# A change to a kernel

A Trainium2 kernel in raw Bass. Each change is traced through the code before it is run; then its result is given, and at the end why.

## The inputs

From the reference program:

~~~python
kernel_name = 'mk_flamingo_gated_d2_seqx_r8_7ef913'
~~~

The reference program's inputs, by name, type and shape:

~~~text
x: float32 [8, 256, 128]
ctx_768: float32 [8, 512, 96]
g_xattn: float32 [2]
g_ffn: float32 [2]
L0_xattn_Wq: float32 [128, 512]
L0_xattn_Wk: float32 [96, 512]
L0_xattn_Wv: float32 [96, 512]
L0_xattn_Wo: float32 [512, 128]
L0_xattn_bo: float32 [128]
L0_ffn_W_qkv: float32 [128, 384]
L0_ffn_b_qkv: float32 [384]
L0_ffn_W_gate: float32 [128, 8]
L0_ffn_b_gate: float32 [8]
L0_ffn_W_experts: float32 [8, 128, 128]
L0_ffn_b_experts: float32 [8, 128]
L1_xattn_Wq: float32 [128, 128]
L1_xattn_bq: float32 [128]
L1_xattn_Wkv: float32 [96, 256]
L1_xattn_bkv: float32 [256]
L1_xattn_Wo: float32 [128, 128]
L1_xattn_bo: float32 [128]
L1_ffn_router_w: float32 [8, 128]
L1_ffn_expert_weights: float32 [8, 128, 128]
~~~

## The kernel

This version passes the check below. Parts that the changes do not touch are left out, as marked.

~~~python
from contextlib import ExitStack
import numpy as np
import concourse.bass as bass
from concourse import mybir
ALU = mybir.AluOpType
ACT = mybir.ActivationFunctionType
AX = mybir.AxisListType
F32 = mybir.dt.float32
BF16 = mybir.dt.bfloat16
U32 = mybir.dt.uint32
P = 128
BATCH, SEQ, KV, CD = 8, 256, 512, 96
QT = SEQ // P
XH, XD = 8, 64
H8, D8 = 16, 8
NPAIR = H8 // 2
NE = 8
KROWS = 6 * D8
MROWS = KROWS + 2
EPS = 1e-5
KEYS = {"F": SEQ, "B": KV}
SLOTS = {"X": 4, "F": 4, "B": 7}
BANKS = 8
HOP, OUT, LAND = .07, .18, 2.0
class Plan:
    def __init__(self):
        self.jobs, self.line, self.wide, self.drain = {}, {}, {}, {}
    def job(self, engine, s, name, b, k, busy, *after):
        key = engine, s, name, b, k
        before = self.line.get((engine, s, name))
        self.jobs[key] = busy, after + ((before,) if before else ())
        self.line[engine, s, name] = key
    def fill(self, engine, wide, s, name, b, k, busy, drain, pe=(), own=()):
        self.wide[s, name, b, k] = wide
        self.drain[s, name, b, k] = engine
        self.job("PE", s, name, b, k, busy, *pe)
        self.job(engine, s, name, b, k, drain, ("PE", s, name, b, k), *own)
def plan_norm(p, s, b, source, last_use):
    p.job("DVE", s, "ls", b, 0, 1.1, source, ("DVE", s, "xh", b - 1, 0))
    p.job("POOL", s, "rs", b, 0, 1.0, ("DVE", s, "ls", b, 0))
    p.job("DVE", s, "xh", b, 0, .85, ("POOL", s, "rs", b, 0), ("PE", s, "ln", b - 1, 0))
    p.fill("DVE", 0, s, "ln", b, 0, .25, .43, [("DVE", s, "xh", b, 0)], last_use)
# ... lines 43 to 70 left out
def plan_gate(p, s, b, busy):
    p.fill("DVE", 0, s, "gate", b, 0, .25, .85, [("DVE", s, "ln", b, 0)], [("DVE", s, "gx", b - 1, len(busy) - 1)])
    p.job("ACT", s, "gx", b, 0, .25, ("DVE", s, "gate", b, 0))
    for k, us in enumerate(busy):
        p.job("DVE", s, "gx", b, k, us, ("ACT", s, "gx", b, 0), ("DVE", s, "moe", b - 1, 3), ("POOL", s, "fin", b - 1, 0))
def plan_moe(p, s, b, last, old):
    for k in range(4):
        freed = "POOL", s, "moe", b - (k < 2), (k - 2) % 4
        p.fill("DVE", 0, s, "moe", b, k, .9, .69, [("DVE", s, "ln", b, 0)], [("DVE", s, "gx", b, last), freed])
        p.job("POOL", s, "moe", b, k, 1.65 if k % 2 else 1.2, ("DVE", s, "moe", b, k))
    p.job("POOL", s, "fin", b, 0, 1.7, ("POOL", s, "moe", b, 3), old)
def plan_stack(p, s, b, busy, writes, source, old):
    p.job("DVE", s, "sp", b, 0, busy, source)
    p.job("SP", s, "sw", b, 0, .4 * writes, ("DVE", s, "sp", b, 0), ("SP", s, "sr", b - 1, 0))
    p.job("SP", s, "sr", b, 0, 2.8 if s == "F" else 1.4, ("SP", s, "sw", b, 0), old)
def plan_attend(p, s, b, stacked, v, units, old):
    n = KEYS[s] // P
    maxima = H8 * n // 4
    for k in range(maxima):
        p.fill("DVE", 1, s, "mx8", b, k, .35, 1.25, stacked, [("DVE", s, "mT8", b - 1, 0)])
    p.fill("DVE", 0, s, "mT8", b, 0, .25, .85, [("DVE", s, "mx8", b, maxima - 1)], [("SP", s, "mw", b - 1, 0)])
    p.job("SP", s, "mw", b, 0, .35, ("DVE", s, "mT8", b, 0), ("SP", s, "mr", b - 1, 0))
    p.job("SP", s, "mr", b, 0, 1.25, ("SP", s, "mw", b, 0), ("PE", s, "e8", b - 1, units - 1))
    for k in range(units):
        g = units * b + k - SLOTS[s]
        p.fill("ACT", 1, s, "e8", b, k, .4, 1.03, [("SP", s, "mr", b, 0)], [("PE", s, "pv8", g // units, g % units // n)])
    for k in range(4):
        p.fill("ACT", 0, s, "pv8", b, k, .6 * n, .39, [("ACT", s, "e8", b, n * (k + 1) - 1), v], [("PE", s, "oT", b - 1, 1)])
    for k in range(QT):
        p.fill("DVE", 0, s, "oT", b, k, .5, .95 if s == "F" else .58, [("ACT", s, "pv8", b, 3)], old)
def plan_f(p, b):
    plan_norm(p, "F", b, ("DVE", "X", "out", b, 0), [("PE", "F", "moe", b - 1, 3)])
    p.fill("ACT", 0, "F", "qk", b, 0, 1.0, 1.95, [("DVE", "F", "ln", b, 0)], [("SP", "F", "sw", b - 1, 0)])
    plan_gate(p, "F", b, (1.2, .9, 1.1))
    plan_stack(p, "F", b, 1.85, 6, ("ACT", "F", "qk", b, 0), ("PE", "F", "e8", b - 1, NPAIR - 1))
    p.fill("DVE", 0, "F", "v8", b, 0, .5, .43, [("DVE", "F", "ln", b, 0)], [("PE", "F", "pv8", b - 1, 3)])
    plan_moe(p, "F", b, 2, ("DVE", "F", "oT", b - 1, 1))
    p.fill("DVE", 0, "F", "wT", b, 0, .25, .4, [("DVE", "F", "gx", b, 2)])
    p.fill("DVE", 0, "F", "wb", b, 0, .45, .49, [("DVE", "F", "wT", b, 0)], [("POOL", "F", "fin", b, 0)])
    plan_attend(p, "F", b, [("SP", "F", "sr", b, 0)], ("DVE", "F", "v8", b, 0), NPAIR,
                [("DVE", "F", "wb", b, 0), ("POOL", "B", "xb", b - 1, 0), ("DVE", "B", "xh", b - 1, 0)])
def plan_k(p, b):
    p.job("SP", "K", "ctx", b, 0, .4, ("PE", "K", "kk", b - 1, 0), ("PE", "K", "vv", b - 1, 1))
    p.fill("ACT", 0, "K", "kk", b, 0, 1.0, 1.4, [("SP", "K", "ctx", b, 0)], [("SP", "K", "sw", b - 1, 0)])
    plan_stack(p, "K", b, 1.85, 3, ("ACT", "K", "kk", b, 0), ("PE", "B", "e8", b - 1, 2 * NPAIR - 1))
    for k in range(2):
        p.fill("DVE", 0, "K", "vv", b, k, .5, .43, [("SP", "K", "ctx", b, 0)], [("PE", "B", "pv8", b - 1, 3)])
def plan_b(p, b):
    plan_norm(p, "B", b, ("DVE", "F", "oT", b, 1), [("PE", "B", "qk", b - 1, 0)])
    p.job("POOL", "B", "xb", b, 0, .75, ("DVE", "F", "oT", b, 1), ("DVE", "B", "out8", b - 1, 0))
    p.fill("DVE", 0, "B", "qk", b, 0, .5, 1.0, [("DVE", "B", "ln", b, 0)], [("SP", "B", "sw", b - 1, 0)])
    plan_stack(p, "B", b, 1.35, 3, ("DVE", "B", "qk", b, 0), ("PE", "B", "e8", b - 1, 2 * NPAIR - 1))
    plan_attend(p, "B", b, [("SP", "K", "sr", b, 0), ("SP", "B", "sr", b, 0)], ("DVE", "K", "vv", b, 1), 2 * NPAIR,
                [("DVE", "B", "aT", b - 1, 0)])
    p.fill("DVE", 0, "B", "aT", b, 0, .25, .43, [("DVE", "B", "oT", b, 1)], [("DVE", "B", "out8", b - 1, 0)])
    p.fill("DVE", 0, "B", "out8", b, 0, .5, .49, [("DVE", "B", "aT", b, 0)], [("POOL", "B", "xb", b, 0), ("POOL", "C", "fin", b - 1, 0)])
def plan_c(p, b):
    plan_norm(p, "C", b, ("DVE", "B", "out8", b, 0), [("PE", "C", "moe", b - 1, 3)])
    plan_gate(p, "C", b, (1.2, .9, .9, 1.6))
    plan_moe(p, "C", b, 3, ("SP", "C", "out", b - 1, 0))
    p.job("SP", "C", "out", b, 0, .43, ("POOL", "C", "fin", b, 0))
def longest_ways(jobs):
    later = {key: [] for key in jobs}
    for key, (_, after) in jobs.items():
        for a in after:
# ... lines 136 to 147 left out
def slack(key):
    return OUT if key[0] == "PE" else LAND if key[0] == "SP" else 0.
def free_banks(wide, bank_free, now):
    if wide:
        i = min(range(0, BANKS, 2), key=lambda i: (max(now, bank_free[i], bank_free[i + 1]), -bank_free[i] - bank_free[i + 1]))
        return max(bank_free[i], bank_free[i + 1]), (i, i + 1)
    i = min(range(BANKS), key=lambda i: (max(now, bank_free[i]), -bank_free[i ^ 1], i))
    return bank_free[i], (i,)
def schedule():
# ... lines 157 to 168 left out
    over, before, order = {}, {}, {e: [] for e in free}
    for _ in range(len(jobs)):
# ... lines 171 to 187 left out
        e, fill = key[0], key[1:]
# ... lines 189 to 201 left out
        for a in later[key]:
            left[a] -= 1
            at[a] = max(at[a], over[key] + HOP * (a[0] != e))
            if left[a] == 0:
                could[a[0]].append(a)
    return order, bank_of, before, p.drain, over
ORDER, BANK, FORMER, DRAIN, OVER = schedule()
FULL_AT, DONE_AT = {}, {}
for n, fill in enumerate(ORDER["PE"]):
    FULL_AT[fill] = n + 1
for e in ("ACT", "DVE"):
    for fill in ORDER[e]:
        if DRAIN.get(fill) == e:
            DONE_AT[fill] = 1 + sum(DRAIN[other] == e for other in DONE_AT)
COUNTS = {
    "X": dict(xin=16, ctx=16, mv=1, rstd=1, xh=1, xb=1, ctb=1, mw=16, mr=16, psum=XH, pch=XH, vch=XH // 2 + 1),
    "F": dict(mv=1, rstd=1, xh=1, split=1, sw=6 * 16, sr=4 * 16, lg=1, eg=1, w=1, used=4, fin=1, mw=16, mr=32,
              xm=2, pch=8, vch=14),
    "K": dict(ctx=16, split=1, sw=3 * 16, sr=2 * 16, vch=2),
    "B": dict(mv=1, rstd=1, xh=1, xb=1, split=1, sw=3 * 16, sr=2 * 16, mw=16, mr=32, pch=1, vch=6),
    "C": dict(mv=1, rstd=1, xh=1, lg=1, eg=1, w=1, used=4, fin=1, out=16, pch=8, vch=15),
}
class Waiter:
    def __init__(self, engine):
        self.engine, self.passed = engine, {}
    def wait_ge(self, sem, value):
        if value > self.passed.get(sem.name, 0):
            self.passed[sem.name] = value
            self.engine.wait_ge(sem, value)
def build(nc, a, out):
    ctx = ExitStack()
    with ctx:
        def sb(name, shape, dt=F32):
            return ctx.enter_context(nc.sbuf_tensor(name, shape, dt))
        def dram(name, shape, dt):
            return nc.dram_tensor(name, shape, dt, kind="Internal").ap()
        def sem(name):
            return ctx.enter_context(nc.semaphore(name))
# ... lines 240 to 249 left out
        wk8 = {"F": sb("wk8F", [P, P]), "B": sb("wk8B", [CD, P])}
        wv8 = {"F": sb("wv8F", [P, P]), "B": sb("wv8B", [CD, P])}
# ... lines 252 to 257 left out
        be = sb("be", [NE, P])
        nhalf = sb("nhalf", [P, QT])
        wg["C"], we["C"] = wg["B"], we["B"]
        def per(streams, name, shape, dt=F32):
            return {s: sb(name + s, shape, dt) for s in streams}
        xin = sb("xin", [P, QT, P])
        x1 = {"F": sb("x1", [P, QT, P]), "C": sb("x3", [P, QT, P])}
# ... lines 265 to 267 left out
        xb = per("XB", "xb", [P, QT, P])
        st6 = per("XFBC", "st6", [P, QT, 6])
        mv = per("XFBC", "mv", [P, QT, 2])
        ve = per("XFBC", "ve", [P, QT])
        rstd = per("XFBC", "rstd", [P, QT])
        xh = per("XFBC", "xh", [P, QT, P])
# ... lines 274 to 288 left out
        qk = {s: sb("qk" + s, [P, width[s]]) for s in "FKB"}
        parts = {s: sb("parts" + s, [P, 3, width[s]], BF16) for s in "FKB"}
        q8 = {s: sb("q8" + s, [P, NPAIR, SEQ], BF16) for s in "FB"}
        k8 = {s: sb("k8" + s, [P, NPAIR, KEYS[s]], BF16) for s in "FB"}
        v8 = {s: sb("v8" + s, [P, KEYS[s] // P, H8, 32]) for s in "FB"}
        mx8 = per("FB", "mx8", [P, QT, H8])
# ... lines 295 to 299 left out
        lg = per("FC", "lg", [P, QT, NE])
        nm = per("FC", "nm", [P, QT])
        eg = per("FC", "eg", [P, QT, NE])
# ... lines 303 to 316 left out
        fin = per("FC", "fin", [P, QT, P])
        mrow_d = dram("mrow_d", [XH, SEQ], F32)
        q_d = {s: dram("q_d" + s, [6, P, SEQ], BF16) for s in "FB"}
        k_d = {"F": dram("k_dF", [6, P, SEQ], BF16), "K": dram("k_dK", [6, P, KV], BF16)}
        m2_d = {s: dram("m2_d" + s, [2, H8, SEQ], BF16) for s in "FB"}
        psum = ctx.enter_context(nc.psum_tensor("psum", [P, BANKS, 512], F32))
        full = sem("full")
        done = {"ACT": sem("act_done"), "DVE": sem("dve_done")}
        S = {s: {n: sem(n + s) for n in COUNTS[s]} for s in COUNTS}
        w_first, w_loaded, c_set, tanh_done, bias_done = sem("w_first"), sem("w_loaded"), sem("c_set"), sem("tanh_done"), sem("bias_done")
        fold_ps, fold_ev = sem("fold_ps"), sem("fold_ev")
        def bank(s, name, b, k):
            i = BANK[s, name, b, k]
            wide = name in ("qp", "vp", "e", "e8", "mx", "mx8")
            return psum[:, i:i + 1 + wide, :].rearrange("p o n -> p (o n)")
        def is_full(s, name, b, k=0):
            return full, FULL_AT.get((s, name, b, k), 0)
        def is_done(s, name, b, k=0):
            fill = s, name, b, k
            return done[DRAIN[fill]] if fill in DRAIN else full, DONE_AT.get(fill, 0)
        def up_to(s, n, b, k):
            return S[s][n], b * COUNTS[s][n] + k
        def after(s, n, b):
            return S[s][n], (b + 1) * COUNTS[s][n]
# ... lines 341 to 354 left out
        W_FIRST, W_LOADS = 16 * len(first), 16 * len(loads)
        MEMSETS = 7
        FIRST_STAGES = "X"
        @block.sync
        def _(engine):
            sp = Waiter(engine)
            def load_x(b):
                sp.wait_ge(*after("X", "xh", b - 1))
                sp.wait_ge(*after("X", "xb", b - 1))
                engine.dma_start(xin[:], a["x"][b:b + 1].rearrange("o (t p) n -> p (o t) n", p=P)).then_inc(S["X"]["xin"], 16)
            def load_ctx(s, b):
                if s == "X":
                    sp.wait_ge(*after("X", "ctb", b - 1))
                    sp.wait_ge(*is_full("X", "vp", b - 1, 1))
                    sp.wait_ge(*is_full("X", "e", b - 1, XH - 1))
                else:
                    sp.wait_ge(*is_full("K", "kk", b - 1))
                    sp.wait_ge(*is_full("K", "vv", b - 1, 1))
                engine.dma_start(cT[s][0:CD], a["ctxT"][b:b + 1].rearrange("o c t -> (o c) t")).then_inc(S[s]["ctx"], 16)
            def store_parts(s, b):
                sp.wait_ge(*after(s, "split", b))
                sp.wait_ge(*after(s, "sr", b - 1))
                if s != "K":
                    for j, n in ((0, 3), (3, 2), (5, 1)):
                        engine.dma_start(q_d[s][j:j + n].rearrange("t p n -> p t n"), parts[s][:, 0:n, 0:SEQ]).then_inc(S[s]["sw"], 16)
                if s != "B":
                    k0, keys = (SEQ, SEQ) if s == "F" else (0, KV)
                    for t, (j, n) in enumerate(((0, 3), (3, 2), (5, 1))):
                        engine.dma_start(k_d[s][j:j + n].rearrange("t p n -> p t n"),
                                         parts[s][:, t:t + 1, k0:k0 + keys].broadcast_to([P, n, keys])).then_inc(S[s]["sw"], 16)
            def load_parts(s, b):
                sp.wait_ge(*after(s, "sw", b))
                to = "F" if s == "F" else "B"
                sp.wait_ge(*is_full(to, "e8", b - 1, NPAIR * KEYS[to] // SEQ - 1))
                for i in range(2):
                    r = 64 * i
                    if s != "K":
                        engine.dma_start(q8[s][r:r + KROWS], q_d[s].rearrange("j (d p i) n -> i (j d) p n", i=2, p=NPAIR)[i])\
                            .then_inc(S[s]["sr"], 16)
                    if s != "B":
                        engine.dma_start(k8[to][r:r + KROWS], k_d[s].rearrange("j (d p i) n -> i (j d) p n", i=2, p=NPAIR)[i])\
                            .then_inc(S[s]["sr"], 16)
            load_x(0)
            for dst, src in first:
                engine.dma_start(dst, src).then_inc(w_first, 16)
            sp.wait_ge(c_set, 1)
            load_ctx("X", 0)
            for dst, src in loads:
                engine.dma_start(dst, src).then_inc(w_loaded, 16)
            sp.wait_ge(c_set, MEMSETS)
            for s, name, b, k in ORDER["SP"]:
                if name == "xin" and b > 0:
                    load_x(b)
                elif name == "ctx" and (s, b) != ("X", 0):
                    load_ctx(s, b)
                elif name == "sw":
                    store_parts(s, b)
                elif name == "sr":
                    load_parts(s, b)
                elif (s, name) == ("X", "mw"):
                    sp.wait_ge(*is_done("X", "mT", b))
                    sp.wait_ge(*after("X", "mr", b - 1))
                    engine.dma_start(mrow_d, mrow[:]).then_inc(S["X"]["mw"], 16)
                elif (s, name) == ("X", "mr"):
                    sp.wait_ge(*after("X", "mw", b))
                    sp.wait_ge(*is_full("X", "e", b - 1, XH - 1))
                    engine.dma_start(qA[CD:CD + 1], mrow_d.rearrange("(o h) n -> o h n", o=1)).then_inc(S["X"]["mr"], 16)
                elif name == "mw":
                    sp.wait_ge(*is_done(s, "mT8", b))
                    sp.wait_ge(*after(s, "mr", b - 1))
                    engine.dma_start(m2_d[s].rearrange("t h n -> h t n"), m2[s][:]).then_inc(S[s]["mw"], 16)
                elif name == "mr":
                    sp.wait_ge(*after(s, "mw", b))
                    sp.wait_ge(*is_full(s, "e8", b - 1, NPAIR * KEYS[s] // SEQ - 1))
                    for i in range(2):
                        engine.dma_start(q8[s][64 * i + KROWS:64 * i + MROWS],
                                         m2_d[s].rearrange("t (p i) n -> i t p n", i=2)[i]).then_inc(S[s]["mr"], 16)
                elif name == "out":
                    sp.wait_ge(*after("C", "fin", b))
                    engine.dma_start(out[b:b + 1].rearrange("o (t p) n -> p (o t) n", p=P), fin["C"][:]).then_inc(S["C"]["out"], 16)
            sp.wait_ge(*after("C", "out", BATCH - 1))
        @block.tensor
        def _(engine):
            pe, mm, transpose = Waiter(engine), nc.tensor.matmul, nc.tensor.transpose
            pe.wait_ge(w_first, W_FIRST)
            for h in range(XH):
                fold = mm(psum[:, h // 4, (h % 4) * P:(h % 4) * P + CD], wqT[:, h, :], wkT[:, h, :], start=True, stop=True)
            fold.then_inc(fold_ps, 1)
            pe.wait_ge(fold_ev, 2)
            for s, name, b, k in ORDER["PE"]:
# ... lines 445 to 451 left out
                if name == "ln":
                    pe.wait_ge(*after(s, "xh", b))
                    for t in range(QT):
                        last = transpose(ps[:, t * P:(t + 1) * P], xh[s][:, t, :], ident[:])
# ... lines 456 to 459 left out
                elif name == "vp":
                    pe.wait_ge(*after("X", "ctx", b))
                    for j in range(2):
                        c = 2 * k + j
# ... lines 464 to 473 left out
                elif name == "e":
                    pe.wait_ge(*after("X", "mr", b))
                    pe.wait_ge(*is_done("X", "qp", b, k // 4))
                    for c in range(KV // P):
                        last = mm(ps[:, c * SEQ:(c + 1) * SEQ], cT["X"][:, c * P:(c + 1) * P], qA[:, k, :], start=True, stop=True)
                elif name == "pv":
                    pe.wait_ge(*is_done("X", "e", b, 2 * k + 1))
                    pe.wait_ge(*is_done("X", "vp", b, 1))
                    for c in range(KV // P):
                        for i in range(2):
                            h = 2 * k + i
                            mm(ps[64 * i:64 * i + 64, 0:SEQ], vX[:, c, h * XD:(h + 1) * XD],
                               prob[s][h % SLOTS[s]][:, c * SEQ:(c + 1) * SEQ], start=(c == 0), stop=(c == KV // P - 1))
                    pe.wait_ge(*up_to("X", "psum", b, 2 * k + 2))
                    for i in range(2):
                        last = mm(ps[64 * i:64 * i + 64, SEQ:2 * SEQ], ones[:], psum_k[(2 * k + i) % 4][:], start=True, stop=True)
# ... lines 490 to 501 left out
                elif name == "kk":
                    pe.wait_ge(*after("K", "ctx", b))
                    last = mm(ps[:, 0:KV], wk8["B"][:], cT["K"][0:CD, :], start=True, stop=True)
                elif name in ("v8", "vv"):
                    if s == "F":
                        pe.wait_ge(*is_done("F", "ln", b))
                    else:
                        pe.wait_ge(*after("K", "ctx", b))
                    for j in range(2):
                        c = 2 * k + j
                        tok = xT["F"][:, c * P:(c + 1) * P] if s == "F" else cT["K"][0:CD, c * P:(c + 1) * P]
                        last = mm(ps[:, j * P:(j + 1) * P], tok, wv8["F" if s == "F" else "B"][:], start=True, stop=True)
                elif name == "gate":
                    pe.wait_ge(*is_done(s, "ln", b))
                    for t in range(QT):
                        last = mm(ps[:, t * NE:(t + 1) * NE], xT[s][:, t * P:(t + 1) * P], wg[s][:], start=True, stop=True)
                elif name == "moe":
                    t, f = divmod(k, 2)
                    pe.wait_ge(*is_done(s, "ln", b))
                    last = mm(ps, xT[s][:, t * P:(t + 1) * P], we[s][:, f * 512:(f + 1) * 512], start=True, stop=True)
                elif name == "mx8":
                    pe.wait_ge(*after(s, "sr", b))
                    if s == "F":
                        for t in range(QT):
                            for i in range(2):
                                o = 2 * SEQ * i + SEQ * t
                                last = mm(ps[:, o:o + SEQ], q8[s][64 * i:64 * i + KROWS, k, t * P:(t + 1) * P],
                                          k8[s][64 * i:64 * i + KROWS, k, :], start=True, stop=True)
                    else:
                        pe.wait_ge(*after("K", "sr", b))
                        p, t = divmod(k, QT)
                        for i in range(2):
                            last = mm(ps[:, KV * i:KV * (i + 1)], q8[s][64 * i:64 * i + KROWS, p, t * P:(t + 1) * P],
                                      k8[s][64 * i:64 * i + KROWS, p, :], start=True, stop=True)
                elif name == "mT8":
                    pe.wait_ge(*is_done(s, "mx8", b, NPAIR * KEYS[s] // SEQ - 1))
                    for t in range(QT):
                        last = transpose(ps[0:H8, t * P:(t + 1) * P], mx8[s][:, t, :], ident[:])
                elif name == "wT":
                    pe.wait_ge(*after(s, "w", b))
                    for t in range(QT):
                        last = transpose(ps[0:NE, t * P:(t + 1) * P], w[s][:, t, :], ident[:])
                elif name == "wb":
                    pe.wait_ge(*is_done("F", "wT", b))
                    for t in range(QT):
                        last = mm(ps[:, t * P:(t + 1) * P], wT[:, t * P:(t + 1) * P], be[:], start=True, stop=True)
                elif name == "e8":
                    pe.wait_ge(*after(s, "mr", b))
                    p, c0 = (k, 0) if s == "F" else (k // 2, 2 * (k % 2))
                    for c in range(2):
# ... lines 552 to 555 left out
                elif name == "pv8":
                    n = KEYS[s] // P
                    pe.wait_ge(*is_done(s, "e8", b, n * (k + 1) - 1))
                    pe.wait_ge(*(is_done("F", "v8", b) if s == "F" else is_done("K", "vv", b, 1)))
                    for c in range(n):
                        for i in range(4):
# ... lines 562 to 580 left out
        def _(engine):
# ... lines 582 to 588 left out
            for s, name, b, k in ORDER["ACT"]:
                if s not in FIRST_STAGES:
                    act.wait_ge(w_loaded, W_LOADS)
                if name == "gx":
                    act.wait_ge(*after(s, "lg", b))
                    nc.scalar.activation(eg[s][:], lg[s][:], ACT.Exp).then_inc(S[s]["eg"], 1)
                    continue
                if name == "cb":
                    act.wait_ge(*after("X", "ctx", b))
                    act.wait_ge(*is_full("X", "mx", b - 1, XH - 1))
                    nc.scalar.activation(cTb[:], cT["X"][0:CD, :], ACT.Copy).then_inc(S["X"]["ctb"], 1)
# ... lines 600 to 616 left out
                elif name in ("qk", "kk"):
                    act.wait_ge(*after(s, "sw", b - 1))
                    for n, j in ((SEQ, 0), (SEQ, 1)) if s == "F" else ((KV, 1),):
                        at = slice(j * SEQ, j * SEQ + n) if s == "F" else slice(0, n)
# ... lines 621 to 624 left out
                elif name == "e8":
                    units = NPAIR * KEYS[s] // SEQ
                    g = units * b + k - SLOTS[s]
                    act.wait_ge(*is_full(s, "pv8", g // units, g % units // (KEYS[s] // P)))
                    nc.scalar.activation(prob[s][(units * b + k) % SLOTS[s]][:], ps, ACT.Exp, scale=float(D8) ** -0.5).then_inc(done["ACT"], 1)
                elif name == "pv8":
                    act.wait_ge(*is_full(s, "oT", b - 1, 1))
                    nc.scalar.activation(oU[s][:, k, :], ps[:, 0:SEQ], ACT.Copy).then_inc(done["ACT"], 1)
        @block.vector
        def _(engine):
            dve = Waiter(engine)
            links = {s: 0 for s in COUNTS}
            def link(s, ins):
                links[s] += 1
                ins.then_inc(S[s]["vch"], 1)
                dve.wait_ge(S[s]["vch"], links[s])
            def row(t):
                return t.rearrange("p (t o) -> p t o", o=1).broadcast_to([P, QT, NE])
            def gate_weights(s, b, k):
                if k == 0:
                    dve.wait_ge(*after(s, "eg", b))
                    link(s, nc.vector.tensor_reduce(sg[s][:], eg[s][:], AX.X, ALU.add))
                    link(s, nc.vector.reciprocal(sg[s][:], sg[s][:]))
# ... lines 648 to 665 left out
                else:
                    dve.wait_ge(*after("C", "fin", b - 1))
                    link(s, nc.vector.tensor_tensor(w[s][:], w0[s][:], w1[s][:], ALU.add))
                    link(s, nc.vector.tensor_reduce(ts[:], w[s][:], AX.X, ALU.add))
# ... lines 670 to 672 left out
                    link(s, nc.vector.tensor_tensor(wp[:], w[s][:], pr[s][:], ALU.mult))
                    nc.vector.tensor_reduce(cb[:], wp[:], AX.X, ALU.add).then_inc(S[s]["w"], 1)
            for s, name, b, k in ORDER["DVE"]:
                if s not in FIRST_STAGES:
                    dve.wait_ge(w_loaded, W_LOADS)
                    dve.wait_ge(c_set, MEMSETS)
                if name == "ls":
# ... lines 680 to 691 left out
                    for t in range(QT):
                        last = nc.vector.bn_aggr(mv[s][:, t, :], st6[s][:, t, :])
                    last.then_inc(S[s]["mv"], 1)
                    continue
                if name == "xh":
                    dve.wait_ge(*after(s, "rstd", b))
                    dve.wait_ge(*is_full(s, "ln", b - 1))
                    for t in range(QT):
                        last = nc.vector.tensor_scalar(xh[s][:, t, :], source[s][:, t, :], mv[s][:, t, 0:1], rstd[s][:, t:t + 1],
                                                       ALU.subtract, ALU.mult)
                    last.then_inc(S[s]["xh"], 1)
                    continue
                if name == "sp":
                    dve.wait_ge(*is_done(s, "kk" if s == "K" else "qk", b))
                    link(s, nc.vector.tensor_tensor(qk[s][:], qk[s][:], parts[s][:, 0, :], ALU.subtract))
                    link(s, nc.vector.tensor_copy(parts[s][:, 1, :], qk[s][:]))
                    nc.vector.tensor_tensor(parts[s][:, 2, :], qk[s][:], parts[s][:, 1, :], ALU.subtract).then_inc(S[s]["split"], 1)
                    continue
                if name == "gx":
# ... lines 711 to 716 left out
                if name == "ln":
                    if s == "X":
                        dve.wait_ge(*is_full("X", "qp", b - 1, 1))
                    else:
                        dve.wait_ge(*is_full(s, "qk" if s == "B" else "moe", b - 1, 0 if s == "B" else 3))
                        if s == "F":
                            dve.wait_ge(*is_full("F", "qk", b - 1))
                            dve.wait_ge(*is_full("F", "v8", b - 1))
                    nc.vector.tensor_copy(xT[s][:], ps[:, 0:SEQ]).then_inc(drained, 1)
                elif name == "qk":
                    dve.wait_ge(*after("B", "sw", b - 1))
                    nc.vector.tensor_scalar(parts[s][:, 0, :], ps[:, 0:SEQ], bq8[s][:, 0:1], None, ALU.add)
                    nc.vector.tensor_scalar(qk[s][:], ps[:, 0:SEQ], bq8[s][:, 0:1], None, ALU.add).then_inc(drained, 1)
                elif name == "mx":
                    dve.wait_ge(*is_full("X", "mT", b - 1))
                    nc.vector.tensor_reduce(mxA[:, :, k], ps.rearrange("p (t n) -> p t n", t=QT), AX.X, ALU.max,
                                            negate=True).then_inc(drained, 1)
                elif name == "mT":
                    dve.wait_ge(*after("X", "mw", b - 1))
                    nc.vector.tensor_copy(mrow[:], ps[0:XH, 0:SEQ]).then_inc(drained, 1)
                elif name == "pv":
# ... lines 738 to 741 left out
                elif name in ("out", "out8"):
                    dve.wait_ge(*after(s, "xb", b))
                    dve.wait_ge(*after("F" if s == "X" else "C", "fin", b - 1))
                    dve.wait_ge(*after("F" if s == "X" else "C", "xh", b - 1))
                    nc.vector.scalar_tensor_tensor(out=x1["F" if s == "X" else "C"][:], in0=tiles,
                                                   scalar=gates[:, 0:1] if s == "X" else gates[:, 1:2], in1=xb[s][:],
                                                   op0=ALU.mult, op1=ALU.add).then_inc(drained, 1)
                elif name == "wb":
                    dve.wait_ge(*after("F", "fin", b))
                    nc.vector.scalar_tensor_tensor(out=fin[s][:], in0=tiles, scalar=gates[:, 2:3], in1=fin[s][:],
                                                   op0=ALU.mult, op1=ALU.add).then_inc(drained, 1)
                elif name == "oT":
# ... lines 754 to 760 left out
                    if s == "F":
                        dve.wait_ge(*is_done("F", "oT", b, k))
                        dve.wait_ge(*is_done("F", "wb", b))
                        dve.wait_ge(*after("B", "xb", b - 1))
                        dve.wait_ge(*after("B", "xh", b - 1))
                        nc.vector.scalar_tensor_tensor(out=xmid[:, k, :], in0=att[s][:, k, :], scalar=gates[:, 2:3],
                                                       in1=fin["F"][:, k, :], op0=ALU.mult, op1=ALU.add).then_inc(S["F"]["xm"], 1)
                elif name == "aT":
                    dve.wait_ge(*is_full("B", "out8", b - 1))
                    nc.vector.tensor_copy(attT[:], ps[:, 0:SEQ]).then_inc(drained, 1)
                elif name in ("v8", "vv"):
                    to = "F" if s == "F" else "B"
                    dve.wait_ge(*is_full(to, "pv8", b - 1, 3))
                    nc.vector.tensor_tensor(
                        v8[to][:, 2 * k:2 * k + 2, :, 0:D8],
# ... lines 776 to 778 left out
                elif name == "gate":
# ... lines 780 to 787 left out
                    link(s, nc.vector.tensor_reduce(nm[s][:], lg[s][:], AX.X, ALU.max, negate=True))
                    nc.vector.tensor_tensor(lg[s][:], lg[s][:], row(nm[s][:]), ALU.add).then_inc(S[s]["lg"], 1)
                elif name == "wT":
                    dve.wait_ge(*is_full("F", "wb", b - 1))
                    nc.vector.tensor_copy(wT[:], ps[0:NE, 0:SEQ]).then_inc(drained, 1)
                elif name == "moe":
                    t, f = divmod(k, 2)
                    dve.wait_ge(*after(s, "w", b))
                    dve.wait_ge(*up_to(s, "used", b, k - 1))
                    nc.vector.tensor_tensor(
                        prod[s][k % 2][:].rearrange("p (e n) -> p e n", e=4), ps.rearrange("p (e n) -> p e n", e=4),
                        w[s][:, t, 4 * f:4 * f + 4].rearrange("p (e o) -> p e o", o=1).broadcast_to([P, 4, P]),
                        ALU.mult).then_inc(drained, 1)
                elif name == "mx8":
                    dve.wait_ge(*is_full(s, "mT8", b - 1))
                    if s == "F":
                        nc.vector.tensor_reduce(mx8[s][:, :, 2 * k:2 * k + 2].rearrange("p t i -> p i t"),
                                                ps.rearrange("p (i t n) -> p i t n", i=2, t=QT), AX.X, ALU.max,
                                                negate=True).then_inc(drained, 1)
                    else:
                        p, t = divmod(k, QT)
                        nc.vector.tensor_reduce(mx8[s][:, t, 2 * p:2 * p + 2], ps.rearrange("p (i n) -> p i n", i=2), AX.X, ALU.max,
                                                negate=True).then_inc(drained, 1)
                elif name == "mT8":
                    dve.wait_ge(*after(s, "mw", b - 1))
                    link(s, nc.vector.tensor_copy(m2[s][:, 0, :], ps[0:H8, 0:SEQ]))
                    nc.vector.tensor_tensor(m2[s][:, 1, :], ps[0:H8, 0:SEQ], m2[s][:, 0, :], ALU.subtract).then_inc(drained, 1)
        @block.gpsimd
        def _(engine):
            pool = Waiter(engine)
            links = {s: 0 for s in COUNTS}
            def link(s, ins):
                links[s] += 1
                ins.then_inc(S[s]["pch"], 1)
                pool.wait_ge(S[s]["pch"], links[s])
            for tile in (cT["X"], ones, cT["K"], k8["F"], k8["B"], v8["F"], v8["B"]):
                engine.memset(tile[:], 1.0).then_inc(c_set, 1)
# ... lines 825 to 830 left out
            for s, name, b, k in ORDER["POOL"]:
                if name == "rs":
                    pool.wait_ge(*after(s, "mv", b))
                    if s in "XFBC":
                        link("X", engine.tensor_scalar(ve[s][:], mv[s][:, :, 1], EPS, None, ALU.add))
                    engine.tensor_tensor(rstd[s][:], ve[s][:], nhalf[:], ALU.pow).then_inc(S[s]["rstd"], 1)
                elif name == "xb":
                    if s == "X":
# ... lines 839 to 843 left out
                    engine.tensor_tensor(xb[s][:], source[s][:], bo[s][:].rearrange("p (o n) -> p o n", o=1)
                                         .broadcast_to([P, QT, P]), ALU.add).then_inc(S[s]["xb"], 1)
                elif name == "e":
                    pool.wait_ge(*is_done("X", "e", b, k))
                    g = XH * b + k - 4
                    pool.wait_ge(*is_full("X", "pv", g // XH, g % XH // 2))
                    pool.wait_ge(*up_to("X", "psum", b, k))
                    p = prob[s][k % SLOTS[s]]
                    link("X", engine.tensor_tensor(half[:], p[:, 0:2 * SEQ], p[:, 2 * SEQ:], ALU.add))
                    engine.tensor_tensor(psum_k[k % 4][:], half[:, 0:SEQ], half[:, SEQ:], ALU.add).then_inc(S["X"]["psum"], 1)
                elif name == "moe":
# ... lines 855 to 857 left out
                    link("X", engine.tensor_tensor(pr_[:, 0:2 * P], pr_[:, 0:2 * P], pr_[:, 2 * P:], ALU.add))
                    if f == 0:
                        engine.tensor_tensor(acc[s][:, t, :], pr_[:, 0:P], pr_[:, P:2 * P], ALU.add).then_inc(S[s]["used"], 1)
                    else:
                        link("X", engine.tensor_tensor(pr_[:, 0:P], pr_[:, 0:P], pr_[:, P:2 * P], ALU.add))
                        pool.wait_ge(*up_to(s, "used", b, k))
                        engine.tensor_tensor(acc[s][:, t, :], acc[s][:, t, :], pr_[:, 0:P], ALU.add).then_inc(S[s]["used"], 1)
                elif name == "fin":
                    pool.wait_ge(*after(s, "used", b))
                    pool.wait_ge(*after(s, "w", b))
                    if s == "F":
                        link("X", engine.tensor_scalar(acc[s][:], acc[s][:], gates[:, 2:3], None, ALU.mult))
                        pool.wait_ge(*after("F", "xm", b - 1))
                    else:
                        for t in range(QT):
                            last = engine.tensor_scalar(acc[s][:, t, :], acc[s][:, t, :], cb[:, t:t + 1], gates[:, 3:4],
                                                        ALU.add, ALU.mult)
                        link("X", last)
                        pool.wait_ge(*after("C", "out", b - 1))
                    engine.tensor_tensor(fin[s][:], acc[s][:], x1[s][:], ALU.add).then_inc(S[s]["fin"], 1)
def kernel(**inputs):
    import concourse.bacc as bacc
    from concourse.bass_utils import run_bass_kernel_spmd
    g = {k: np.asarray(v) for k, v in inputs.items()}
    def dh(m):
        return m.reshape(m.shape[:-1] + (H8, D8)).swapaxes(-1, -2).reshape(m.shape)
    wqkv, bqkv = g["L0_ffn_W_qkv"], g["L0_ffn_b_qkv"]
    wkv, bkv = g["L1_xattn_Wkv"], g["L1_xattn_bkv"]
    arrays = {
        "x": g["x"], "ctxT": g["ctx_768"].transpose(0, 2, 1), "g_xattn": g["g_xattn"], "g_ffn": g["g_ffn"],
        "ident": np.eye(P, dtype=np.float32),
        "iota": np.tile(np.arange(NE, dtype=np.float32), (P, 1)),
        "wqT": g["L0_xattn_Wq"].reshape(P, XH, XD).transpose(2, 1, 0),
        "wkT": g["L0_xattn_Wk"].reshape(CD, XH, XD).transpose(2, 1, 0),
        "wvx": g["L0_xattn_Wv"], "wox": g["L0_xattn_Wo"].reshape(XH // 2, P, P).transpose(1, 0, 2),
        "boX": g["L0_xattn_bo"], "boB": g["L1_xattn_bo"],
        "wq8F": dh(wqkv[:, :P]), "wk8F": dh(wqkv[:, P:2 * P]), "wv8F": wqkv[:, 2 * P:],
        "bq8F": dh(bqkv[:2 * P].reshape(2, P)).T, "bv8F": bqkv[2 * P:],
        "wq8B": dh(g["L1_xattn_Wq"]), "wk8B": dh(wkv[:, :P]), "wv8B": wkv[:, P:],
        "bq8B": np.stack([dh(g["L1_xattn_bq"]), dh(bkv[:P])], axis=1), "bv8B": bkv[P:],
# ... lines 898 to 903 left out
    handles = {k[3:]: nc.dram_tensor(k, v.shape, mybir.dt.from_np(v.dtype), kind="ExternalInput").ap()
               for k, v in arrays.items()}
    out = nc.dram_tensor("out", (BATCH, SEQ, P), F32, kind="ExternalOutput").ap()
# ... lines 907 to 910 left out
~~~

## The check

Each version is built for the chip and then run in the instruction-level simulator with its race detector on. The run must end, and the outputs must be finite and agree with the reference within bounds. A version can fail by a data race, a semaphore race, a deadlock, NaN or inf, wrong values, a read of memory that it has not written, or a refusal by the build. The simulator fills memory that was never written with NaN and refuses most reads of bytes that still belong to an earlier tile.

## Change 1, to the kernel above

~~~diff
--- before.py
+++ after.py
@@ -81,13 +81,14 @@
     p.job("POOL", s, "fin", b, 0, 1.7, ("POOL", s, "moe", b, 3), old)
 def plan_stack(p, s, b, busy, writes, source, old):
     p.job("DVE", s, "sp", b, 0, busy, source)
-    p.job("SP", s, "sw", b, 0, .4 * writes, ("DVE", s, "sp", b, 0), ("SP", s, "sr", b - 1, 0))
-    p.job("SP", s, "sr", b, 0, 2.8 if s == "F" else 1.4, ("SP", s, "sw", b, 0), old)
+    p.job("SP", s, "sw", b, 0, .4 * writes, ("DVE", s, "sp", b, 0), ("SP", s, "sr", b - 1, 1))
+    for k in range(2):
+        p.job("SP", s, "sr", b, k, 2.6 if s == "F" else 1.3, ("SP", s, "sw", b, 0), ("PE", *old, b - 1, (4 if s == "F" else 8) * k + 3 + 4 * (s != "F")))
 def plan_attend(p, s, b, stacked, v, units, old):
     n = KEYS[s] // P
     maxima = H8 * n // 4
     for k in range(maxima):
-        p.fill("DVE", 1, s, "mx8", b, k, .35, 1.25, stacked, [("DVE", s, "mT8", b - 1, 0)])
+        p.fill("DVE", 1, s, "mx8", b, k, .35, 1.25, [("SP", x, "sr", b, 2 * k // maxima) for x in stacked], [("DVE", s, "mT8", b - 1, 0)])
     p.fill("DVE", 0, s, "mT8", b, 0, .25, .85, [("DVE", s, "mx8", b, maxima - 1)], [("SP", s, "mw", b - 1, 0)])
     p.job("SP", s, "mw", b, 0, .35, ("DVE", s, "mT8", b, 0), ("SP", s, "mr", b - 1, 0))
     p.job("SP", s, "mr", b, 0, 1.25, ("SP", s, "mw", b, 0), ("PE", s, "e8", b - 1, units - 1))
@@ -102,25 +103,25 @@
     plan_norm(p, "F", b, ("DVE", "X", "out", b, 0), [("PE", "F", "moe", b - 1, 3)])
     p.fill("ACT", 0, "F", "qk", b, 0, 1.0, 1.95, [("DVE", "F", "ln", b, 0)], [("SP", "F", "sw", b - 1, 0)])
     plan_gate(p, "F", b, (1.2, .9, 1.1))
-    plan_stack(p, "F", b, 1.85, 6, ("ACT", "F", "qk", b, 0), ("PE", "F", "e8", b - 1, NPAIR - 1))
+    plan_stack(p, "F", b, 1.85, 6, ("ACT", "F", "qk", b, 0), ("F", "e8"))
     p.fill("DVE", 0, "F", "v8", b, 0, .5, .43, [("DVE", "F", "ln", b, 0)], [("PE", "F", "pv8", b - 1, 3)])
     plan_moe(p, "F", b, 2, ("DVE", "F", "oT", b - 1, 1))
     p.fill("DVE", 0, "F", "wT", b, 0, .25, .4, [("DVE", "F", "gx", b, 2)])
     p.fill("DVE", 0, "F", "wb", b, 0, .45, .49, [("DVE", "F", "wT", b, 0)], [("POOL", "F", "fin", b, 0)])
-    plan_attend(p, "F", b, [("SP", "F", "sr", b, 0)], ("DVE", "F", "v8", b, 0), NPAIR,
+    plan_attend(p, "F", b, "F", ("DVE", "F", "v8", b, 0), NPAIR,
                 [("DVE", "F", "wb", b, 0), ("POOL", "B", "xb", b - 1, 0), ("DVE", "B", "xh", b - 1, 0)])
 def plan_k(p, b):
     p.job("SP", "K", "ctx", b, 0, .4, ("PE", "K", "kk", b - 1, 0), ("PE", "K", "vv", b - 1, 1))
     p.fill("ACT", 0, "K", "kk", b, 0, 1.0, 1.4, [("SP", "K", "ctx", b, 0)], [("SP", "K", "sw", b - 1, 0)])
-    plan_stack(p, "K", b, 1.85, 3, ("ACT", "K", "kk", b, 0), ("PE", "B", "e8", b - 1, 2 * NPAIR - 1))
+    plan_stack(p, "K", b, 1.85, 3, ("ACT", "K", "kk", b, 0), ("B", "e8"))
     for k in range(2):
         p.fill("DVE", 0, "K", "vv", b, k, .5, .43, [("SP", "K", "ctx", b, 0)], [("PE", "B", "pv8", b - 1, 3)])
 def plan_b(p, b):
     plan_norm(p, "B", b, ("DVE", "F", "oT", b, 1), [("PE", "B", "qk", b - 1, 0)])
     p.job("POOL", "B", "xb", b, 0, .75, ("DVE", "F", "oT", b, 1), ("DVE", "B", "out8", b - 1, 0))
     p.fill("DVE", 0, "B", "qk", b, 0, .5, 1.0, [("DVE", "B", "ln", b, 0)], [("SP", "B", "sw", b - 1, 0)])
-    plan_stack(p, "B", b, 1.35, 3, ("DVE", "B", "qk", b, 0), ("PE", "B", "e8", b - 1, 2 * NPAIR - 1))
-    plan_attend(p, "B", b, [("SP", "K", "sr", b, 0), ("SP", "B", "sr", b, 0)], ("DVE", "K", "vv", b, 1), 2 * NPAIR,
+    plan_stack(p, "B", b, 1.35, 3, ("DVE", "B", "qk", b, 0), ("B", "e8"))
+    plan_attend(p, "B", b, "KB", ("DVE", "K", "vv", b, 1), 2 * NPAIR,
                 [("DVE", "B", "aT", b - 1, 0)])
     p.fill("DVE", 0, "B", "aT", b, 0, .25, .43, [("DVE", "B", "oT", b, 1)], [("DVE", "B", "out8", b - 1, 0)])
     p.fill("DVE", 0, "B", "out8", b, 0, .5, .49, [("DVE", "B", "aT", b, 0)], [("POOL", "B", "xb", b, 0), ("POOL", "C", "fin", b - 1, 0)])
@@ -215,10 +216,10 @@
             DONE_AT[fill] = 1 + sum(DRAIN[other] == e for other in DONE_AT)
 COUNTS = {
     "X": dict(xin=16, ctx=16, mv=1, rstd=1, xh=1, xb=1, ctb=1, mw=16, mr=16, psum=XH, pch=XH, vch=XH // 2 + 1),
-    "F": dict(mv=1, rstd=1, xh=1, split=1, sw=6 * 16, sr=4 * 16, lg=1, eg=1, w=1, used=4, fin=1, mw=16, mr=32,
+    "F": dict(mv=1, rstd=1, xh=1, split=1, sw=6 * 16, sr=8 * 16, lg=1, eg=1, w=1, used=4, fin=1, mw=16, mr=32,
               xm=2, pch=8, vch=14),
-    "K": dict(ctx=16, split=1, sw=3 * 16, sr=2 * 16, vch=2),
-    "B": dict(mv=1, rstd=1, xh=1, xb=1, split=1, sw=3 * 16, sr=2 * 16, mw=16, mr=32, pch=1, vch=6),
+    "K": dict(ctx=16, split=1, sw=3 * 16, sr=4 * 16, vch=2),
+    "B": dict(mv=1, rstd=1, xh=1, xb=1, split=1, sw=3 * 16, sr=4 * 16, mw=16, mr=32, pch=1, vch=6),
     "C": dict(mv=1, rstd=1, xh=1, lg=1, eg=1, w=1, used=4, fin=1, out=16, pch=8, vch=15),
 }
 class Waiter:
@@ -382,18 +383,21 @@
                     for t, (j, n) in enumerate(((0, 3), (3, 2), (5, 1))):
                         engine.dma_start(k_d[s][j:j + n].rearrange("t p n -> p t n"),
                                          parts[s][:, t:t + 1, k0:k0 + keys].broadcast_to([P, n, keys])).then_inc(S[s]["sw"], 16)
-            def load_parts(s, b):
+            def load_parts(s, b, k):
                 sp.wait_ge(*after(s, "sw", b))
                 to = "F" if s == "F" else "B"
-                sp.wait_ge(*is_full(to, "e8", b - 1, NPAIR * KEYS[to] // SEQ - 1))
+                sp.wait_ge(*is_full(to, "e8", b - 1, NPAIR * KEYS[to] // SEQ // 2 * (k + 1) - 1))
+                pairs = slice(NPAIR // 2 * k, NPAIR // 2 * (k + 1))
                 for i in range(2):
-                    r = 64 * i
+                    rows = slice(64 * i, 64 * i + KROWS)
                     if s != "K":
-                        engine.dma_start(q8[s][r:r + KROWS], q_d[s].rearrange("j (d p i) n -> i (j d) p n", i=2, p=NPAIR)[i])\
-                            .then_inc(S[s]["sr"], 16)
+                        engine.dma_start(q8[s][rows, pairs, :].rearrange("r p n -> r (p n)"),
+                                         q_d[s].rearrange("j (i d p) n -> i d j p n", i=2, p=NPAIR)[i, :, :, pairs]
+                                         .rearrange("d j p n -> d j (p n)")).then_inc(S[s]["sr"], 16)
                     if s != "B":
-                        engine.dma_start(k8[to][r:r + KROWS], k_d[s].rearrange("j (d p i) n -> i (j d) p n", i=2, p=NPAIR)[i])\
-                            .then_inc(S[s]["sr"], 16)
+                        engine.dma_start(k8[to][rows, pairs, :].rearrange("r p n -> r (p n)"),
+                                         k_d[s].rearrange("j (i d p) n -> i d j p n", i=2, p=NPAIR)[i, :, :, pairs]
+                                         .rearrange("d j p n -> d j (p n)")).then_inc(S[s]["sr"], 16)
             load_x(0)
             for dst, src in first:
                 engine.dma_start(dst, src).then_inc(w_first, 16)
@@ -410,7 +414,7 @@
                 elif name == "sw":
                     store_parts(s, b)
                 elif name == "sr":
-                    load_parts(s, b)
+                    load_parts(s, b, k)
                 elif (s, name) == ("X", "mw"):
                     sp.wait_ge(*is_done("X", "mT", b))
                     sp.wait_ge(*after("X", "mr", b - 1))
@@ -428,7 +432,7 @@
                     sp.wait_ge(*is_full(s, "e8", b - 1, NPAIR * KEYS[s] // SEQ - 1))
                     for i in range(2):
                         engine.dma_start(q8[s][64 * i + KROWS:64 * i + MROWS],
-                                         m2_d[s].rearrange("t (p i) n -> i t p n", i=2)[i]).then_inc(S[s]["mr"], 16)
+                                         m2_d[s].rearrange("t (i p) n -> i t p n", i=2)[i]).then_inc(S[s]["mr"], 16)
                 elif name == "out":
                     sp.wait_ge(*after("C", "fin", b))
                     engine.dma_start(out[b:b + 1].rearrange("o (t p) n -> p (o t) n", p=P), fin["C"][:]).then_inc(S["C"]["out"], 16)
@@ -520,7 +524,7 @@
                     pe.wait_ge(*is_done(s, "ln", b))
                     last = mm(ps, xT[s][:, t * P:(t + 1) * P], we[s][:, f * 512:(f + 1) * 512], start=True, stop=True)
                 elif name == "mx8":
-                    pe.wait_ge(*after(s, "sr", b))
+                    pe.wait_ge(*up_to(s, "sr", b, COUNTS[s]["sr"] // 2 * (1 + 2 * k // (NPAIR * KEYS[s] // SEQ))))
                     if s == "F":
                         for t in range(QT):
                             for i in range(2):
@@ -528,8 +532,8 @@
                                 last = mm(ps[:, o:o + SEQ], q8[s][64 * i:64 * i + KROWS, k, t * P:(t + 1) * P],
                                           k8[s][64 * i:64 * i + KROWS, k, :], start=True, stop=True)
                     else:
-                        pe.wait_ge(*after("K", "sr", b))
                         p, t = divmod(k, QT)
+                        pe.wait_ge(*up_to("K", "sr", b, COUNTS["K"]["sr"] // 2 * (1 + 2 * p // NPAIR)))
                         for i in range(2):
                             last = mm(ps[:, KV * i:KV * (i + 1)], q8[s][64 * i:64 * i + KROWS, p, t * P:(t + 1) * P],
                                       k8[s][64 * i:64 * i + KROWS, p, :], start=True, stop=True)
@@ -801,12 +805,12 @@
                 elif name == "mx8":
                     dve.wait_ge(*is_full(s, "mT8", b - 1))
                     if s == "F":
-                        nc.vector.tensor_reduce(mx8[s][:, :, 2 * k:2 * k + 2].rearrange("p t i -> p i t"),
+                        nc.vector.tensor_reduce(mx8[s][:].rearrange("p t (i q) -> p i t q", i=2)[:, :, :, k],
                                                 ps.rearrange("p (i t n) -> p i t n", i=2, t=QT), AX.X, ALU.max,
                                                 negate=True).then_inc(drained, 1)
                     else:
                         p, t = divmod(k, QT)
-                        nc.vector.tensor_reduce(mx8[s][:, t, 2 * p:2 * p + 2], ps.rearrange("p (i n) -> p i n", i=2), AX.X, ALU.max,
+                        nc.vector.tensor_reduce(mx8[s][:, t, :].rearrange("p (i q) -> p i q", i=2)[:, :, p], ps.rearrange("p (i n) -> p i n", i=2), AX.X, ALU.max,
                                                 negate=True).then_inc(drained, 1)
                 elif name == "mT8":
                     dve.wait_ge(*after(s, "mw", b - 1))
@@ -880,7 +884,7 @@
     from concourse.bass_utils import run_bass_kernel_spmd
     g = {k: np.asarray(v) for k, v in inputs.items()}
     def dh(m):
-        return m.reshape(m.shape[:-1] + (H8, D8)).swapaxes(-1, -2).reshape(m.shape)
+        return np.moveaxis(m.reshape(m.shape[:-1] + (NPAIR, 2, D8)), -3, -1).reshape(m.shape)
     wqkv, bqkv = g["L0_ffn_W_qkv"], g["L0_ffn_b_qkv"]
     wkv, bkv = g["L1_xattn_Wkv"], g["L1_xattn_bkv"]
     arrays = {
~~~

### Trace

1. Hunks in order.
   - `plan_stack`: `sr` becomes two jobs, k = 0 and 1. `sw` follows `sr` (b-1, 1), and each half follows its own `e8` unit of b-1.
   - `plan_attend`: `mx8` k depends on `sr` half `2 * k // maxima`. `stacked` becomes "F" or "KB".
   - `plan_f`, `plan_k`, `plan_b`: the `old` argument becomes a pair.
   - `COUNTS`: `sr` F 64 to 128, K 32 to 64, B 32 to 64.
   - `load_parts(s, b, k)`: loads half of the pairs of `q8`/`k8`, with DRAM rows read as (i d p) and SBUF rows ordered (d j).
   - SP loop: passes k.
   - `mr`: `m2_d` is read as (i p).
   - PE `mx8`: waits on half counts of `sr`.
   - DVE `mx8`: writes columns i*8+k for F, i*8+p for B.
   - `dh`: new column order.

2. Layout. H8 = 16, D8 = 8, NPAIR = 8. The new `dh` reshapes to (p=8, i=2, d=8) and moves p last, so a column is i*64 + d*8 + p and the head is still 2p+i. A 1-D bias has three axes after the reshape, so axis -3 exists; the (2, P) bias has four. `"j (i d p) n"` with i=2, p=8 gives d=8 and the same index. Head pairing by partition block is kept.

3. Do q and k rows still meet? The destination is 48 rows and the source is d=8 by j=6, so row r = 6d + j for both `q8` and `k8`. Before it was 8j + d. The `mx8` matmul contracts all 48 rows, with q part j and k part j of the same d on one row, so the sum has the same terms. KROWS..MROWS (rows 48, 49 and 112, 113) are untouched: the slice is 64i to 64i+48. The ones in `k8` at those rows survive.

4. Are the DMA patterns legal? (p n) is contiguous on both sides: p steps by n in DRAM, and `q8[s]` is [P, 8, 256]. For F a run is 4*256 bf16 = 2048 bytes; for K it is 4*512 bf16 = 4096 bytes. The destination shape is [48, 1024] and the source is [8, 6, 1024], equal at 49152 elements. SBUF partitions come only from dim 0, as required; here it steps one row. No printed line shows whether the builder demands equal shapes, so this remains a small build risk and nothing firmer. Descriptor counts are tiny beside 65,535.

5. Maxima. F: `mx8[s][:]` viewed p i t q at q=k is [128, 2, 2] with steps 8 and 16, matching the reduce of `p i t n`. The eight trips k=0, 4, 7 write columns {0,8}, {4,12}, {7,15}. B: sixteen trips, p = 0..7, t = 0..1, columns p and 8+p. All 16 columns are written before `mT8`, which waits for the last `mx8`. Row i*8+p of `m2_d` is then read by `"t (i p) n -> i t p n"`, which puts it in block i, pair p. The values agree.

6. Reuse of `q8`/`k8` across batches. The wait is `NPAIR * KEYS[to] // SEQ // 2 * (k + 1) - 1`: F gives e8 units 3 and 7, B gives 7 and 15. For B unit k uses p = k // 2, so units 0..7 cover pairs 0..3, exactly the first half. The `mx8` reads of b-1 precede those e8 units on PE, since e8 waits for `mr`, which waits for `mw`, `mT8` and every `mx8`. The write-after-read closes. The plan names the same units: 4k+3 for F, 8k+7 for B. The DRAM stacks are not overwritten early either, as `store_parts` waits for `after(s, "sr", b - 1)`, the whole count. No cycle appears in these edges.

7. Totals. F: two halves by two i by (q and k) is 8 DMAs, 128. K and B: two halves by two i is 4 DMAs, 64. `COUNTS` agrees.

8. Now the half waits. PE has `pe.wait_ge(*up_to(s, "sr", b, COUNTS[s]["sr"] // 2 * (1 + 2 * k // (NPAIR * KEYS[s] // SEQ))))`.
   - F, b=0, k=0: 64 * (1 + 0//8) = 64. k=3: 64. k=4: 128. k=7: 128.
   - F, b=1, k=0: 128 + 64 = 192.
   - B, b=0: k=0..7 wait for 32, k=8..15 for 64, and K's waits are the same.

   Which increments can bring F `sr` to 64? Half 0 issues four DMAs and half 1 issues four, all `.then_inc(S[s]["sr"], 16)` on the one semaphore.

9. Does anything make half 1 start after half 0 has landed? `load_parts(s, b, 1)` waits for `after(s, "sw", b)`, already passed by half 0, and for `is_full(to, "e8", b - 1, ...)`. At b=0 that is `FULL_AT.get(..., 0)` = 0, so there is no wait at all. At b>0 it concerns the previous batch's matmuls, which say nothing of half 0 of this batch. No line waits on `sr` between the halves. The same stream's `mw` cannot stand between them, since it needs `mx8` k=4 and up, hence half 1. Another stream's job placed between could carry an indirect order through PE; `schedule` is partly left out, so its placement is unseen, but both halves become ready together at b=0 behind one `sw`, and no edge asks for such a separation.

10. Consequence. The Trainium skill's page on DMA bandwidth and descriptors states that each of up to 16 engines posts its own +1, that completion is not FIFO per issuing engine, and that with two DMAs in flight on one semaphore a wait for the first one's count can pass through the second's early increments. HWDGE even posts 16-k at once: here the slowest dims are 48 and 8, so k is 8, and each DMA contributes 8 immediately. Eight F DMAs in flight contribute 8*8 = 64 before any data lands. The wait for 64 at `mx8` k=0 can then pass with pairs 0..3 unwritten. For B and K four DMAs give 32 at once, equal to their first wait. The intermediate wait can be met by different increments.

11. Could the `Waiter` or another wait cover it? `Waiter` only drops waits already passed. The other PE wait in the B branch, on K `sr`, has the same half count. The full-count waits, 128 and 64, are sound, since every increment is needed and the next batch cannot begin before `after(s, "sr", b - 1)`. The old code waited only for full counts, so this ambiguity is new.

12. Weighing. Layout, maxima, reuse and totals close. The half waits of step 8 do not: increments of halves 0 and 1 on one semaphore are unordered. A stale read of `q8`/`k8` follows from it, but the ambiguous wait is the root and is met first. The unequal shapes in step 4 are a lesser risk at build. The forecast is a semaphore race on `sr`, at the first `mx8` wait.

Verdict before the run: it fails with a semaphore race (chance of passing: 7 in 100).

### Result

The version failed with a semaphore race.

~~~text
SemaphoreRace: PE (I-890) waits for semaphore $120 srF >= 64, which can be met by SP (I-127) (incremented it to 16), SP (I-128) (incremented it to 32), SP (I-129) (incremented it to 48), SP (I-130) (incremented it to 64) and also by SP (I-131) (incremented it to 80), SP (I-132) (incremented it to 96), SP (I-133) (incremented it to 112), SP (I-134) (incremented it to 128): on hardware the wait may pass after either.
~~~

## Trying a fix

Steps 8 to 10 found this fault: in the message PE I-890 waits for srF >= 64, while SP I-127 to I-130 are half 0 and I-131 to I-134 half 1. Each half needs its own semaphore, for K and B too; `store_parts` must wait for both.

~~~diff
--- before.py
+++ after.py
@@ -217,8 +217,8 @@
 COUNTS = {
     "X": dict(xin=16, ctx=16, mv=1, rstd=1, xh=1, xb=1, ctb=1, mw=16, mr=16, psum=XH, pch=XH, vch=XH // 2 + 1),
-    "F": dict(mv=1, rstd=1, xh=1, split=1, sw=6 * 16, sr=8 * 16, lg=1, eg=1, w=1, used=4, fin=1, mw=16, mr=32,
+    "F": dict(mv=1, rstd=1, xh=1, split=1, sw=6 * 16, sr=4 * 16, sr1=4 * 16, lg=1, eg=1, w=1, used=4, fin=1, mw=16, mr=32,
               xm=2, pch=8, vch=14),
-    "K": dict(ctx=16, split=1, sw=3 * 16, sr=4 * 16, vch=2),
-    "B": dict(mv=1, rstd=1, xh=1, xb=1, split=1, sw=3 * 16, sr=4 * 16, mw=16, mr=32, pch=1, vch=6),
+    "K": dict(ctx=16, split=1, sw=3 * 16, sr=2 * 16, sr1=2 * 16, vch=2),
+    "B": dict(mv=1, rstd=1, xh=1, xb=1, split=1, sw=3 * 16, sr=2 * 16, sr1=2 * 16, mw=16, mr=32, pch=1, vch=6),
     "C": dict(mv=1, rstd=1, xh=1, lg=1, eg=1, w=1, used=4, fin=1, out=16, pch=8, vch=15),
 }
@@ -376,4 +376,5 @@
                 sp.wait_ge(*after(s, "split", b))
                 sp.wait_ge(*after(s, "sr", b - 1))
+                sp.wait_ge(*after(s, "sr1", b - 1))
                 if s != "K":
                     for j, n in ((0, 3), (3, 2), (5, 1)):
@@ -389,4 +390,5 @@
                 sp.wait_ge(*is_full(to, "e8", b - 1, NPAIR * KEYS[to] // SEQ // 2 * (k + 1) - 1))
                 pairs = slice(NPAIR // 2 * k, NPAIR // 2 * (k + 1))
+                landed = S[s]["sr1" if k else "sr"]
                 for i in range(2):
                     rows = slice(64 * i, 64 * i + KROWS)
@@ -394,9 +396,9 @@
                         engine.dma_start(q8[s][rows, pairs, :].rearrange("r p n -> r (p n)"),
                                          q_d[s].rearrange("j (i d p) n -> i d j p n", i=2, p=NPAIR)[i, :, :, pairs]
-                                         .rearrange("d j p n -> d j (p n)")).then_inc(S[s]["sr"], 16)
+                                         .rearrange("d j p n -> d j (p n)")).then_inc(landed, 16)
                     if s != "B":
                         engine.dma_start(k8[to][rows, pairs, :].rearrange("r p n -> r (p n)"),
                                          k_d[s].rearrange("j (i d p) n -> i d j p n", i=2, p=NPAIR)[i, :, :, pairs]
-                                         .rearrange("d j p n -> d j (p n)")).then_inc(S[s]["sr"], 16)
+                                         .rearrange("d j p n -> d j (p n)")).then_inc(landed, 16)
             load_x(0)
             for dst, src in first:
@@ -525,5 +527,6 @@
                     last = mm(ps, xT[s][:, t * P:(t + 1) * P], we[s][:, f * 512:(f + 1) * 512], start=True, stop=True)
                 elif name == "mx8":
-                    pe.wait_ge(*up_to(s, "sr", b, COUNTS[s]["sr"] // 2 * (1 + 2 * k // (NPAIR * KEYS[s] // SEQ))))
+                    half_at = "sr1" if k >= NPAIR * KEYS[s] // SEQ // 2 else "sr"
+                    pe.wait_ge(*after(s, half_at, b))
                     if s == "F":
                         for t in range(QT):
@@ -534,5 +537,5 @@
                     else:
                         p, t = divmod(k, QT)
-                        pe.wait_ge(*up_to("K", "sr", b, COUNTS["K"]["sr"] // 2 * (1 + 2 * p // NPAIR)))
+                        pe.wait_ge(*after("K", half_at, b))
                         for i in range(2):
                             last = mm(ps[:, KV * i:KV * (i + 1)], q8[s][64 * i:64 * i + KROWS, p, t * P:(t + 1) * P],
~~~

Each wait now needs every increment of its half: 64 for F and 32 for K and B per batch. The next batch adds to either semaphore only after `store_parts` has waited for both. Three more semaphores are used, with the total likely within the 256 on the core, of which some are reserved. The remaining risk is a hidden value or race fault in the new layout, which no run has yet reached; the plan edges and waits for reuse agree, so a pass is likely. Chance of passing: 86 in 100.

The patched version passed the check.

The patched version passes, so the race on F is gone and no later fault stopped it; it was not run on a chip. The patch cures the fault and gives up no overlap of the change. K and B are mended alike, though no run tested those hunks alone. "`store_parts` must wait for both" is not proven: without the half 0 wait, the left-out job order might still order the reads.

## Why change 1 failed

The Trainium skill's page on DMA bandwidth and descriptors gives the rule: with two DMAs in flight on one semaphore, a wait for the first one's count can pass before its data has landed. Before the change every `mx8` wait asked for the full count of `sr`, which needs every increment of the batch. A chip could feed `mx8` unwritten or stale `q8`/`k8` rows (not run).

The trace in hindsight. The forecast was right. Steps 8 and 9 decided it: the half-count wait, and no ordering between the halves. One clause of step 9 is false: the halves do not become ready together in the plan, because `job` appends `before`, the previous job of the same engine, stream and name, so `sr` half 1 follows `sr` half 0. That edge only orders the plan and puts no wait on `sr` in the kernel, so the step's conclusion stands. In step 10, 48 and 8 share a largest divisor of 8, so each HWDGE DMA can post 8 at once. That figure assumes the instructions carry those dims.

Step 9 left open whether unseen `schedule` lines put an ordering job between the halves; the message settles it for the batch it names. Step 4's doubt about unequal shapes is settled too: the build reached the race check, and the patched version keeps those shapes and passes.

To carry over. When a DMA group is split so that a consumer can start on the first part, check whether the parts share a semaphore: a wait for the partial count is sound only if the later part is not issued before the earlier one has landed, or if each part has its own semaphore.
